# A change to a kernel

A Trainium2 kernel in raw Bass. Each change is traced through the code before it is run; then its result is given, and at the end why.

## The inputs

From the reference program:

~~~python
kernel_name = 'mk_xattn_seq_d1_seqx_r2_3ba68d'
~~~

The reference program's inputs, by name, type and shape:

~~~text
x: float32 [2, 2048, 512]
ctx_1024: float32 [2, 154, 512]
mask_BxS2_ik0: int32 [2, 154]
L0_xattn_ln0_w: float32 [512]
L0_xattn_ln0_b: float32 [512]
L0_xattn_qkv_w: float32 [1536, 512]
L0_xattn_sa_proj_w: float32 [512, 512]
L0_xattn_ln1_w: float32 [512]
L0_xattn_ln1_b: float32 [512]
L0_xattn_q_w: float32 [512, 512]
L0_xattn_k_w: float32 [512, 512]
L0_xattn_v_w: float32 [512, 512]
L0_xattn_ca_proj_w: float32 [512, 512]
L0_xattn_ln2_w: float32 [512]
L0_xattn_ln2_b: float32 [512]
L0_xattn_fc1_w: float32 [2048, 512]
L0_xattn_fc1_b: float32 [2048]
L0_xattn_fc2_w: float32 [512, 2048]
L0_xattn_fc2_b: float32 [512]
~~~

## The kernel

This version passes the check below. Parts that the changes do not touch are left out, as marked.

~~~python
import math
from contextlib import ExitStack
import concourse.bass as bass
from concourse import mybir
P = 128
ALU = mybir.AluOpType
ACT = mybir.ActivationFunctionType
F32 = mybir.dt.float32
F32R = mybir.dt.float32r
I32 = mybir.dt.int32
AX_X = mybir.AxisListType.X
HEAD_DIM = 32
HEADS_PER_GROUP = P // HEAD_DIM
TOK = 512
SUB = TOK // P
EPS = 1e-5
MASK_BIAS = -10000.0
class Memory:
# ... lines 19 to 23 left out
        self.nc.all_engine_barrier()
    def sbuf(self, name, shape, dtype=F32):
        return self.stack.enter_context(self.nc.sbuf_tensor(f"{self.phase}_{name}", shape, dtype))
    def psum(self, name, shape):
        return self.stack.enter_context(self.nc.psum_tensor(f"{self.phase}_{name}", shape, F32))
    def sem(self, name):
        self.sems.append(self.nc.alloc_semaphore(f"{self.phase}_{name}"))
        return self.sems[-1]
def wait_alone(eng, sem, value, passed):
    eng.wait_ge(sem, value)
    eng.sem_inc(passed, 1)
def product(nc, out, left, right, first, last):
    (left_high, left_low), (right_high, right_low) = left, right
    nc.tensor.matmul(out, left_high, right_high, start=first, stop=False)
    nc.tensor.matmul(out, left_high, right_low, start=False, stop=False)
    return nc.tensor.matmul(out, left_low, right_high, start=False, stop=last)
def make_identity(nc, pool, identity, ident_done):
    nc.gpsimd.memset(identity[:], 0.0).then_inc(ident_done, 1)
    pool.wait_ge(ident_done, 1)
    nc.gpsimd.affine_select(out=identity[:], in_=identity[:], compare_op=ALU.not_equal, fill=1.0, base=0,
                            pattern=[[-1, P]], channel_multiplier=1).then_inc(ident_done, 1)
def token_phase(nc, name, x_in, ln_w, ln_b, attn=None, proj_w=None, x_out=None, v_w=None, v_out=None,
                qk=(), xn_out=None):
    dim = x_in.shape[1]
    tiles = x_in.shape[0] // TOK
    chunks = dim // P
    out_groups = dim // P
    n_v = SUB if v_w is not None else 0
    n_qk = len(qk) * out_groups
    n_out = n_v + n_qk
    n_early = n_out - out_groups if n_out > out_groups else n_out // 2
    slots = 4
    weights = ([proj_w] if proj_w is not None else []) + ([v_w] if v_w is not None else []) + [w for w, _ in qk]
    i_proj = 0
    i_v = 1 if proj_w is not None else 0
    i_qk = i_v + (1 if v_w is not None else 0)
    with ExitStack() as stack:
        m = Memory(nc, stack, name)
        w_raw = m.sbuf("w_raw", [P, 2, chunks, dim])
        w_high = m.sbuf("w_high", [P, len(weights), chunks, dim], F32R) if weights else None
        w_low = m.sbuf("w_low", [P, len(weights), chunks, dim], F32R) if weights else None
        gain = m.sbuf("gain", [P, chunks])
        shift = m.sbuf("shift", [P, chunks])
        identity = m.sbuf("identity", [P, P])
        x = m.sbuf("x", [P, 2, SUB, dim])
        stats = m.sbuf("stats", [P, SUB, 6])
        moments = m.sbuf("moments", [P, SUB, 2])
        var = m.sbuf("var", [P, SUB])
        rstd = m.sbuf("rstd", [P, SUB])
        minus_half = m.sbuf("minus_half", [P, SUB])
        xn = m.sbuf("xn", [P, 2, SUB, dim])
        xt = m.sbuf("xt", [P, chunks, TOK])
        xt_high = m.sbuf("xt_high", [P, 2, chunks, TOK], F32R)
        xt_low = m.sbuf("xt_low", [P, 2, chunks, TOK], F32R)
        if attn is not None:
            a_raw = m.sbuf("a_raw", [P, 2, chunks, TOK])
            a_high = m.sbuf("a_high", [P, 2, chunks, TOK], F32R)
            a_low = m.sbuf("a_low", [P, 2, chunks, TOK], F32R)
        if n_qk:
            r_high = m.sbuf("r_high", [P, slots, TOK], F32R)
# ... lines 84 to 91 stand in the diff
        ln_loaded = m.sem("ln_loaded")
        ident_done = m.sem("ident_done")
        waits_passed = m.sem("waits_passed")
        x_loaded = [m.sem(f"x_loaded{u}") for u in range(2)]
        a_loaded = [m.sem(f"a_loaded{u}") for u in range(2)]
        a_high_done = m.sem("a_high_done")
        a_ready = m.sem("a_ready")
        x_stored = [m.sem(f"x_stored{u}") for u in range(2)]
        proj_done = m.sem("proj_done")
        x_ready = m.sem("x_ready")
        stats_done = m.sem("stats_done")
        moments_done = m.sem("moments_done")
        var_done = m.sem("var_done")
        rstd_done = m.sem("rstd_done")
        xn_ready = m.sem("xn_ready")
        turn_done = m.sem("turn_done")
        xt_done = m.sem("xt_done")
        xt_high_done = m.sem("xt_high_done")
        xt_ready = m.sem("xt_ready")
        xt_stored = [m.sem(f"xt_stored{u}") for u in range(2)]
        result_done = m.sem("result_done")
        high_done = m.sem("high_done")
        result_read = m.sem("result_read")
        stored = [m.sem(f"stored{k}") for k in range(slots)]
        v_stored = [m.sem(f"v_stored{s}") for s in range(SUB)]
        x_view = x_in.rearrange("(t s p) d -> t p s d", p=P, s=SUB)
        with nc.Block() as block:
            @block.sync
            def _(sp):
                def load_attn(t, u):
                    sp.dma_start(a_raw[:, u], attn.rearrange("(c p) t -> p c t", p=P)[:, :, bass.ds(t * TOK, TOK)]
                                 ).then_inc(a_loaded[u], 16)
                def load_x(t, u):
                    sp.dma_start(x[:, u], x_view[t]).then_inc(x_loaded[u], 16)
                if attn is not None:
                    load_attn(0, 0)
                load_x(0, 0)
                sp.dma_start(gain[:], ln_w).then_inc(ln_loaded, 16)
                sp.dma_start(shift[:], ln_b).then_inc(ln_loaded, 16)
                for k, w in enumerate(weights):
                    if k >= 2:
                        sp.wait_ge(w_ready, k - 1)
                    sp.dma_start(w_raw[:, k % 2], w.rearrange("(c p) n -> p c n", p=P)).then_inc(w_loaded[k % 2], 16)
                if attn is not None:
                    load_attn(1, 1)
                load_x(1, 1)
                def store_results(t, u, items):
                    for n in items:
                        wait_alone(sp, result_read, t * n_out + n + 1, waits_passed)
                        if n < n_v:
                            sp.dma_start(v_out[bass.ds(t * TOK + n * P, P), :], v_sb[:, n]).then_inc(v_stored[n], 16)
                        else:
                            k = n - n_v
                            to, group = qk[k // out_groups][1], k % out_groups
# ... lines 146 to 155 stand in the diff
                            x_stored[u], 16)
                    if xn_out is not None:
                        wait_alone(sp, xt_ready, chunks * (t + 1), waits_passed)
                        for part, src in ((0, xt_high), (1, xt_low)):
                            sp.dma_start(xn_out[part].rearrange("(c p) t -> p c t", p=P)[:, :, bass.ds(t * TOK, TOK)],
                                         src[:, u].bitcast(F32)).then_inc(xt_stored[u], 16)
                    if reload:
                        wait_alone(sp, xn_ready, SUB * (t + 1), waits_passed)
# ... lines 164 to 175 stand in the diff
                    if xn_out is not None:
                        sp.wait_ge(xt_stored[u], 32 * tiles // 2)
                for k in range(slots if n_qk else 0):
                    sp.wait_ge(stored[k], 32 * tiles * (n_qk // slots))
                for s in range(n_v):
                    sp.wait_ge(v_stored[s], 16 * tiles)
            @block.gpsimd
            def _(pool):
                make_identity(nc, pool, identity, ident_done)
                nc.gpsimd.memset(minus_half[:], -0.5).then_inc(ident_done, 1)
                pool.wait_ge(ident_done, 3)
                def inverse_root(t):
                    pool.wait_ge(var_done, 2 * (t + 1))
                    nc.gpsimd.tensor_tensor(rstd[:], var[:], minus_half[:], ALU.pow).then_inc(rstd_done, 1)
                with pool.Fori(0, tiles) as t:
                    inverse_root(t)
            @block.tensor
            def _(pe):
                def w_parts(k, c, cols):
# ... lines 195 to 217 stand in the diff
                    for n in items:
                        if not (isinstance(t, int) and t == 0 and n < 4):
                            pe.wait_ge(result_read, t * n_out + n - 3)
                        for c in range(chunks):
                            if n < n_v:
                                mm = product(nc, result[:, n % 4],
                                             (xt_high[:, u, c, n * P:(n + 1) * P], xt_low[:, u, c, n * P:(n + 1) * P]),
                                             w_parts(i_v, c, slice(0, dim)), c == 0, c == chunks - 1)
                            else:
                                k = n - n_v
                                group = k % out_groups
                                mm = product(nc, result[:, n % 4],
# ... lines 230 to 257 stand in the diff
                    for c in range(chunks):
# ... lines 259 to 269 stand in the diff
                        if n < n_v:
                            continue
                        k = n - n_v
                        act.wait_ge(result_done, t * n_out + n + 1)
                        act.wait_ge(stored[k % slots], 32 * (t * (n_qk // slots) + k // slots))
                        nc.scalar.activation(r_high[:, k % slots], result[:, n % 4], ACT.Copy).then_inc(high_done, 1)
                def high_attn(t, u):
                    act.wait_ge(a_loaded[u], 16 * (t // 2 + 1))
                    if not (isinstance(t, int) and t < 2):
                        act.wait_ge(proj_done, SUB * (t - 1))
                    nc.scalar.activation(a_high[:, u], a_raw[:, u], ACT.Copy).then_inc(a_high_done, 1)
                if attn is not None:
                    high_attn(0, 0)
                for k in range(len(weights)):
                    act.wait_ge(w_loaded[k % 2], 16 * (k // 2 + 1))
# ... lines 285 to 295 stand in the diff
                split_turned(0, 0)
                body(0, 0, True, True)
                body(1, 1, True, True)
                with act.Fori(1, tiles // 2 - 1) as pair:
                    body(2 * pair, 0, True, True)
                    body(2 * pair + 1, 1, True, True)
                body(tiles - 2, 0, True, False)
                body(tiles - 1, 1, False, False)
            @block.vector
            def _(dve):
                def norm(t, u):
                    dve.wait_ge(x_loaded[u], 16 * (t // 2 + 1))
# ... lines 308 to 314 stand in the diff
                        if proj_w is not None:
                            dve.wait_ge(x_ready, SUB * t + s + 1)
                        return nc.vector.bn_stats(stats[:, s], x[:, u, s]).then_inc(stats_done, 1)
                    def moments_of(s):
                        nc.vector.bn_aggr(moments[:, s], stats[:, s]).then_inc(moments_done, 1)
                    def var_of(a, b):
                        dve.wait_ge(moments_done, SUB * t + b)
                        nc.vector.tensor_scalar(var[:, a:b], moments[:, a:b, 1], EPS, None, ALU.add).then_inc(var_done, 1)
                    half = SUB // 2
                    for s in range(half):
                        stats_of(s)
                    dve.wait_ge(stats_done, SUB * t + half)
                    for s in range(half, SUB):
                        stats_of(s)
                    for s in range(half):
                        moments_of(s)
                    dve.wait_ge(stats_done, SUB * (t + 1))
                    var_of(0, half)
                    for s in range(half, SUB):
                        moments_of(s)
                    var_of(half, SUB)
                    dve.wait_ge(rstd_done, t + 1)
                    for s in range(SUB):
                        nc.vector.tensor_scalar(xn[:, u, s], x[:, u, s], moments[:, s, 0:1], rstd[:, s:s + 1],
                                                ALU.subtract, ALU.mult).then_inc(xn_ready, 1)
                def low_turned(t, u):
                    for c in range(chunks):
                        dve.wait_ge(xt_high_done, chunks * t + c + 1)
                        nc.vector.tensor_tensor(xt_low[:, u, c], xt[:, c], xt_high[:, u, c].bitcast(F32),
                                                ALU.subtract).then_inc(xt_ready, 1)
                def low_parts(t, items):
                    for n in items:
                        if n < n_v:
                            dve.wait_ge(result_done, t * n_out + n + 1)
                            dve.wait_ge(v_stored[n], 16 * t)
                            nc.vector.tensor_copy(v_sb[:, n], result[:, n % 4]).then_inc(result_read, 1)
                        else:
                            k = n - n_v
                            dve.wait_ge(high_done, t * n_qk + k + 1)
                            nc.vector.tensor_tensor(r_low[:, k % slots], result[:, n % 4],
                                                    r_high[:, k % slots].bitcast(F32), ALU.subtract).then_inc(result_read, 1)
                def low_attn(t, u):
                    dve.wait_ge(a_high_done, t + 1)
# ... lines 358 to 370 stand in the diff
                for k in range(len(weights)):
                    dve.wait_ge(w_high_done, k + 1)
                    nc.vector.tensor_tensor(w_low[:, k], w_raw[:, k % 2], w_high[:, k].bitcast(F32),
                                            ALU.subtract).then_inc(w_ready, 1)
                    if k == 0:
                        norm(0, 0)
                if attn is not None:
                    low_attn(1, 1)
                low_turned(0, 0)
                body(0, 0, True, True)
                body(1, 1, True, True)
                with dve.Fori(1, tiles // 2 - 1) as pair:
                    body(2 * pair, 0, True, True)
                    body(2 * pair + 1, 1, True, True)
                body(tiles - 2, 0, True, False)
                body(tiles - 1, 1, False, False)
def order_of_work(steps, heads, n_parts, products, sums, n_sums, first_steps, item_cost):
    group_cost = 4.3
    exp_cost = 2.2
    bank_turn = 4.6
    pool_cost = 20.8
    signal = 1.2
    products, sums = list(products), list(sums)
    order = []
    clock = 0.0
    second = first = 0
    second_end = [-9.0, -9.0]
    item_read = [-9.0, -9.0]
    exp_end = []
    exp_free, pool_free = 0.0, 22.0
    sum_ready = {}
    while second < steps * heads or first < n_parts or products or sums:
        behind = first < n_parts * (second / heads / first_steps + 0.02)
        choices = []
        if second < steps * heads and first >= min(n_parts, n_parts * (second / heads / first_steps - 0.04)):
            if second // heads - 4 not in [n + of * steps for _, (_, n, of) in products]:
                choices.append((second_end[-2] + bank_turn, 0, "second"))
        if first < n_parts and behind:
            choices.append((item_read[-2] + signal if first % 2 == 0 else 0.0, 1, "first"))
        if products:
            step, (_, n, of) = products[0]
            if second >= step * heads and (of == -1 or len(exp_end) >= heads * (n + 1)):
                late = second >= (step - 1) * heads + 6
                choices.append((exp_end[heads * (n + 1) - 1] + signal if of == 0 else 0.0, 0.5 if late else 2, "product"))
        if sums:
            step, (_, n, of) = sums[0]
            if second >= step * heads and of == -1:
                choices.append(((22.0 if n == n_sums - 1 else 4.0) + signal, 2.5, "sum"))
            elif second >= step * heads and n in sum_ready:
                choices.append((sum_ready[n] + signal, 2.5, "sum"))
        if not choices:
            choices = [(0.0, 0, "first" if first < n_parts else "product" if products else "sum")]
        ready = [choice for choice in choices if choice[0] <= clock]
        start, _, what = min(ready, key=lambda choice: choice[1]) if ready else min(choices)
        clock = max(clock, start)
        if what == "second":
            order.append(("second", second, 0))
            clock += 1
            second_end.append(clock)
            exp_free = max(exp_free + 0.2, clock + 0.9) + exp_cost
# ... lines 431 to 441 left out
        else:
            order.append((products if what == "product" else sums).pop(0)[1])
            clock += group_cost
    return order
def attention_phase(nc, name, q_t, k_t, v, out, keys, tiles_per_stage, mask_rows=None):
# ... lines 447 to 457 left out
    masked = mask_rows is not None
# ... lines 459 to 478 left out
    n_turned = n_max if n_max <= 32 else P
# ... lines 480 to 534 left out
    for job, n in position.items():
# ... lines 536 to 545 left out
        for j, tiles in enumerate(sets):
            if what == "second" and number == heads * (steps - n_k + tiles[-1]) + heads - 1:
                traffic.append((n, "k", j, of))
            if what == "weigh" and number == steps - n_k + tiles[-1]:
# ... lines 550 to 552 left out
    with ExitStack() as stack:
# ... lines 554 to 558 left out
        v_sb = m.sbuf("v_sb", [P, n_k, P])
# ... lines 560 to 564 left out
        row_max = m.sbuf("row_max", [P, n_turned])
# ... lines 566 to 571 left out
        first = m.psum("first", [P, 2, item_banks * TOK])
        second = m.psum("second", [P, 2, TOK])
        weighted = m.psum("weighted", [P, n_acc, TOK])
        total = m.psum("total", [P, n_acc, TOK])
# ... lines 576 to 586 left out
        turned = m.sem("turned")
# ... lines 588 to 598 left out
        waits_passed = m.sem("waits_passed")
        def ge(eng, sem, value, alone=False):
            if isinstance(value, int) and value <= 0:
                return
            if alone and not isinstance(value, int):
                wait_alone(eng, sem, value, waits_passed)
# ... lines 605 to 608 left out
        with nc.Block() as block:
            @block.sync
            def _(sp):
                def stacked(dst, src, parts, rows, cols, sem):
                    for j, part in enumerate(parts):
                        sp.dma_start(dst[j * HEAD_DIM:(j + 1) * HEAD_DIM].bitcast(F32),
                                     src[part, rows, cols].rearrange("(a d) t -> d a t", d=HEAD_DIM)).then_inc(sem, 16)
# ... lines 616 to 635 left out
                def load_v(g, j):
                    b, group = group_of(g)
                    k0, n = sets[j][0], len(sets[j])
                    sp.dma_start(v_sb[0:width, k0:k0 + n],
# ... lines 640 to 644 left out
                def load_q_hold(i, h):
                    group, cols = query_slice(i)
                    a, n = head_sets[h][0], len(head_sets[h])
                    stacked(q_hold[:, a:a + n], q_t, (0, 1, 0), bass.ds(group * P + a * HEAD_DIM, n * HEAD_DIM), cols,
                            q_hold_loaded[h])
                def load_q_move(i):
                    group, cols = query_slice(i)
                    stacked(q_move[:, i % 2], q_t, (0, 1, 0), bass.ds(group * P, P), cols, q_move_loaded)
# ... lines 653 to 657 left out
                def store_out(i, r):
                    n = i * r_tiles + r
                    ge(sp, mean_done, n + 1, alone=True)
                    group, cols = query_slice(i, r, TOK)
                    sp.dma_start(out[bass.ds(group * P, P), cols], mean[:, r % n_acc]).then_inc(out_stored[r % n_acc], 16)
                def stage(i, g, qt):
                    first_one = isinstance(i, int) and i == 0
                    last = isinstance(i, int) and i == stages - 1
                    last2 = isinstance(i, int) and i >= stages - 2
                    new_next = (qt + 1) % stages_per_group == 0 and not last
                    new_after = (qt + 2) % stages_per_group == 0 and not last2
                    after = (i + 2) // stages_per_group if isinstance(i, int) or stages_per_group == 1 else g + 1
# ... lines 670 to 709 left out
                with sp.Fori(peel, groups - 2) as g:
# ... lines 711 to 721 left out
            def _(pool):
# ... lines 723 to 726 left out
                def add_pairs(i):
                    for p in range(n_sums):
# ... lines 729 to 731 left out
                        nc.gpsimd.tensor_tensor(pair_sum[0:width, p % 2], expo[0:width, t % p_slots],
                                                expo[0:width, (t + 1) % p_slots], ALU.add).then_inc(pair_done, 1)
                add_pairs(0)
                with pool.Fori(1, stages) as i:
                    add_pairs(i)
            @block.tensor
            def _(pe):
                def first_pass(i, part):
# ... lines 740 to 747 left out
                    if long:
                        mm = nc.tensor.matmul(first[:, n % 2, half * TOK:(half + 1) * TOK],
# ... lines 750 to 752 left out
                    else:
                        mm = nc.tensor.matmul(first[:, n % 2, half * keys:(half + 1) * keys],
                                              q_hold[0:score_rows, a, (s + half) * P:(s + half + 1) * P],
                                              k_move[0:score_rows, a], start=True, stop=True)
                    if half == 1:
                        mm.then_inc(first_done, 1)
                def turn_max(i):
                    ge(pe, row_max_done, i + 1)
                    nc.tensor.transpose(first[0:n_turned, 0, 0:P], row_max[:], identity[:]).then_inc(turned, 1)
                def second_pass(i, n):
                    t, a = n // heads, n % heads
                    r, k = t // n_k, t % n_k
                    if a == 0 and r == 0:
                        for j, tiles in enumerate(sets):
                            if k == tiles[0]:
# ... lines 768 to 775 left out
                def weigh(i, t):
                    r, k = t // n_k, t % n_k
                    if r == 0:
                        for j, tiles in enumerate(sets):
                            if k == tiles[0]:
# ... lines 781 to 784 left out
                    for a in range(heads):
                        cols = slice(a * HEAD_DIM, (a + 1) * HEAD_DIM)
                        mm = nc.tensor.matmul(weighted[cols, r % n_acc], v_sb[0:width, k, cols],
                                              expo[0:width, t % p_slots, a], start=k == 0, stop=k == n_k - 1)
                    mm.then_inc(weighted_done, 1)
                def add_up(i, p):
# ... lines 791 to 794 left out
                    for a in range(heads):
                        cols = slice(a * HEAD_DIM, (a + 1) * HEAD_DIM)
                        mm = nc.tensor.matmul(total[cols, r % n_acc], ones[0:width], pair_sum[0:width, p % 2, a],
                                              start=k == 0, stop=k == sums_per_tile - 1)
                    mm.then_inc(total_done, 1)
# ... lines 800 to 819 left out
                with pe.Fori(1, stages - 1) as i:
# ... lines 821 to 828 left out
            def _(act):
# ... lines 830 to 838 left out
                def take_weighted(i, r):
# ... lines 840 to 842 left out
                    nc.scalar.activation(unscaled[:], weighted[:, r % n_acc], ACT.Copy).then_inc(weighted_read, 1)
                def take_total(i, r):
# ... lines 845 to 847 left out
                    nc.scalar.activation(sums[:], total[:, r % n_acc], ACT.Copy).then_inc(sums_read, 1)
# ... lines 849 to 859 left out
                with act.Fori(1, stages) as i:
# ... lines 861 to 863 left out
            def _(dve):
# ... lines 865 to 871 left out
                def maxima(i, n):
# ... lines 873 to 880 left out
                    else:
                        if n == 0:
                            ge(dve, turned, i)
# ... lines 884 to 887 left out
                def split_max(i):
                    if long:
                        ge(dve, first_read, n_reads * i + n_items)
                        ge(dve, turned, i)
                        nc.vector.tensor_reduce(row_max[:, 0:n_max], part_max[:], AX_X, ALU.max).then_inc(row_max_done, 1)
                    ge(dve, max_loaded, 32 * i)
                    ge(dve, turned, i + 1)
# ... lines 895 to 898 left out
                def divide(i, r, part):
                    n = i * r_tiles + r
                    if part < 2:
                        ge(dve, sums_read, n + 1)
                        ge(dve, mean_done, n)
                        cols = slice(part * (TOK // 2), (part + 1) * (TOK // 2))
                        nc.vector.reciprocal(inverse[:, cols], sums[:, cols]).then_inc(inverse_done, 1)
# ... lines 906 to 930 left out
                with dve.Fori(1, stages - 1) as i:
# ... lines 932 to 937 left out
def context_phase(nc, ctx_t, mask, k_w, v_w, k_t, v, mask_rows):
    dim, keys = ctx_t.shape
    batches, batch_keys = mask.shape
    chunks = dim // P
# ... lines 942 to 944 left out
    with ExitStack() as stack:
# ... lines 946 to 954 left out
        v_sb = m.sbuf("v_sb", [P, pieces, dim])
        mask_raw = m.sbuf("mask_raw", [batches, batch_keys], I32)
        bias = m.sbuf("bias", [batches, batch_keys])
        bias_high = m.sbuf("bias_high", [batches, batch_keys], F32R)
        bias_low = m.sbuf("bias_low", [batches, batch_keys], F32R)
        result = m.psum("result", [P, 4 + pieces, TOK])
# ... lines 961 to 963 left out
        high_done = m.sem("high_done")
# ... lines 965 to 970 left out
        with nc.Block() as block:
            @block.sync
            def _(sp):
# ... lines 974 to 984 left out
                for n in range(pieces):
                    sp.wait_ge(result_ready, chunks + n + 1)
                    sp.dma_start(v[n * piece:(n + 1) * piece, :], v_sb[0:piece, n]).then_inc(stored, 16)
                sp.wait_ge(stored, 16 * (2 + 2 * chunks + pieces))
            @block.scalar
            def _(act):
                act.wait_ge(c_loaded, 16)
                nc.scalar.activation(c_high[:], c_raw[:], ACT.Copy).then_inc(high_done, 1)
                for k in range(2):
                    act.wait_ge(w_loaded[k], 16)
                    nc.scalar.activation(w_high[:, k], raw[:, k], ACT.Copy).then_inc(high_done, 1)
                for g in range(chunks):
                    act.wait_ge(product_done, g + 1)
                    nc.scalar.activation(k_high[:, g], result[:, g, 0:keys], ACT.Copy).then_inc(k_high_done, 1)
            @block.vector
            def _(dve):
                dve.wait_ge(high_done, 1)
                nc.vector.tensor_tensor(c_low[:], c_raw[:], c_high[:].bitcast(F32), ALU.subtract).then_inc(split_done, 1)
                for k in range(2):
                    dve.wait_ge(high_done, k + 2)
# ... lines 1005 to 1007 left out
                nc.vector.tensor_scalar(bias[:], mask_raw[:], -1.0, 1.0, ALU.mult, ALU.add).then_inc(bias_done, 1)
                dve.wait_ge(bias_done, 1)
                nc.vector.tensor_scalar(bias[:], bias[:], MASK_BIAS * math.sqrt(HEAD_DIM), None,
                                        ALU.mult).then_inc(bias_done, 1)
                dve.wait_ge(bias_done, 2)
                nc.vector.tensor_copy(bias_high[:], bias[:]).then_inc(bias_done, 1)
                dve.wait_ge(bias_done, 3)
                nc.vector.tensor_tensor(bias_low[:], bias[:], bias_high[:].bitcast(F32), ALU.subtract).then_inc(bias_done, 1)
                for g in range(chunks):
                    dve.wait_ge(k_high_done, g + 1)
                    nc.vector.tensor_tensor(k_low[:, g], result[:, g, 0:keys], k_high[:, g].bitcast(F32),
                                            ALU.subtract).then_inc(result_ready, 1)
                for n in range(pieces):
                    dve.wait_ge(product_done, chunks + n + 1)
                    nc.vector.tensor_copy(v_sb[0:piece, n], result[0:piece, chunks + n]).then_inc(result_ready, 1)
            @block.tensor
            def _(pe):
                pe.wait_ge(split_done, 2)
                for g in range(chunks):
                    for c in range(chunks):
                        cols = slice(g * P, (g + 1) * P)
                        mm = product(nc, result[:, g, 0:keys], (w_high[:, 0, c, cols], w_low[:, 0, c, cols]),
                                     (c_high[:, c], c_low[:, c]), c == 0, c == chunks - 1)
                    mm.then_inc(product_done, 1)
                pe.wait_ge(split_done, 3)
                for n in range(pieces):
                    for c in range(chunks):
                        cols = slice(n * piece, (n + 1) * piece)
                        mm = product(nc, result[0:piece, chunks + n], (c_high[:, c, cols], c_low[:, c, cols]),
                                     (w_high[:, 1, c], w_low[:, 1, c]), c == 0, c == chunks - 1)
                    mm.then_inc(product_done, 1)
def mlp_phase(nc, x_in, xn, w1, b1, w2, b2, out):
    dim, hidden = w1.shape
    tiles = x_in.shape[0] // TOK
    chunks = dim // P
# ... lines 1043 to 1047 left out
    slots = 2
    with ExitStack() as stack:
# ... lines 1050 to 1057 left out
        xt_high = m.sbuf("xt_high", [P, 2, chunks, TOK], F32R)
# ... lines 1059 to 1061 left out
        h_high = m.sbuf("h_high", [P, slots, TOK], F32R)
        h_low = m.sbuf("h_low", [P, slots, TOK], F32R)
        hidden_sum = m.psum("hidden_sum", [P, ring, TOK])
        out_sum = m.psum("out_sum", [P, SUB, TOK])
        w_loaded = [m.sem(f"w_loaded{k}") for k in range(2)]
        w_high_done = m.sem("w_high_done")
        w_ready = m.sem("w_ready")
# ... lines 1069 to 1079 left out
        waits_passed = m.sem("waits_passed")
        def in_sums(eng, body):
            body(0, 0)
            body(1, 1)
            with eng.Fori(1, tiles // 2 - 1) as pair:
                body(2 * pair, 0)
                body(2 * pair + 1, 1)
            body(tiles - 2, 0)
            body(tiles - 1, 1)
        with nc.Block() as block:
            @block.sync
            def _(sp):
                x_view = x_in.rearrange("(t s p) d -> t p s d", p=P, s=SUB)
                out_view = out.rearrange("(t s p) d -> t p s d", p=P, s=SUB)
                def load(t, u):
                    for part, to in ((0, xt_high), (1, xt_low)):
# ... lines 1096 to 1098 left out
                def load_set(k):
                    j = k // 2
                    if k >= 2:
                        sp.wait_ge(w_ready, k - 1)
# ... lines 1103 to 1114 left out
                def traffic(t, u):
                    wait_alone(sp, out_done, SUB * (t + 1), waits_passed)
                    sp.dma_start(out_view[t], x[:, u]).then_inc(stored[u], 16)
                    if not (isinstance(t, int) and t >= tiles - 2):
                        wait_alone(sp, stored[u], 16 * (t // 2 + 1), waits_passed)
                        load(t + 2, u)
                in_sums(sp, traffic)
                for u in range(2):
                    sp.wait_ge(stored[u], 16 * tiles // 2)
            @block.tensor
            def _(pe):
                def first_product(t, u, j):
                    if j == 0:
                        pe.wait_ge(xn_loaded[u], 32 * (t // 2 + 1))
                    if isinstance(t, int) and t == 0 and j % per_set == 0:
                        pe.wait_ge(w_ready, 2 * (j // per_set) + 1)
                    if not (isinstance(t, int) and t == 0 and j < ring):
                        pe.wait_ge(gelu_done, steps * t + j - ring + 1)
                    cols = slice(j % per_set * P, (j % per_set + 1) * P)
                    for c in range(chunks):
                        mm = product(nc, hidden_sum[:, j % ring],
                                     (w1_high[:, j // per_set, c, cols], w1_low[:, j // per_set, c, cols]),
                                     (xt_high[:, u, c], xt_low[:, u, c]), c == 0, c == chunks - 1)
                    mm.then_inc(hidden_done, 1)
                def second_product(t, j):
                    if isinstance(t, int) and t == 0 and j % per_set == 0:
                        pe.wait_ge(w_ready, 2 * (j // per_set) + 2)
                    pe.wait_ge(h_ready, steps * t + j + 1)
                    for s in range(SUB):
                        if j == 0 and not (isinstance(t, int) and t == 0):
                            pe.wait_ge(out_done, SUB * (t - 1) + s + 1)
                        cols = slice(s * P, (s + 1) * P)
                        mm = product(nc, out_sum[:, s], (h_high[:, j % slots, cols], h_low[:, j % slots, cols]),
                                     (w2_high[:, j // per_set, j % per_set], w2_low[:, j // per_set, j % per_set]),
                                     j == 0, j == steps - 1)
                    mm.then_inc(h_used, 1)
                def tile(t, u):
                    for j in range(steps):
# ... lines 1153 to 1155 left out
                        elif not (isinstance(t, int) and t == 0):
                            second_product(t - 1, steps - lag + j)
                in_sums(pe, tile)
                for j in range(steps - lag, steps):
                    second_product(tiles - 1, j)
            @block.scalar
            def _(act):
                def gelu(t, j):
                    act.wait_ge(hidden_done, steps * t + j + 1)
                    if not (isinstance(t, int) and t == 0 and j < 2):
                        act.wait_ge(h_ready, steps * t + j - 1)
                    nc.scalar.activation(h[:, j % 2], hidden_sum[:, j % ring], ACT.Gelu,
                                         bias=b1_col[:, j:j + 1]).then_inc(gelu_done, 1)
                def split_high(k):
                    act.wait_ge(w_loaded[k % 2], 16 * (k // 2 + 1))
                    to = w1_high if k % 2 == 0 else w2_high
                    nc.scalar.activation(to[:, k // 2], raw[:, k % 2], ACT.Copy).then_inc(w_high_done, 1)
# ... lines 1173 to 1180 left out
            def _(dve):
                def split_h(t, j):
                    dve.wait_ge(gelu_done, steps * t + j + 1)
                    if not (isinstance(t, int) and t == 0 and j < slots):
                        dve.wait_ge(h_used, steps * t + j - slots + 1)
                    nc.vector.tensor_copy(h_high[:, j % slots], h[:, j % 2]).then_inc(h_high_done, 1)
                    dve.wait_ge(h_high_done, steps * t + j + 1)
                    nc.vector.tensor_tensor(h_low[:, j % slots], h[:, j % 2], h_high[:, j % slots].bitcast(F32),
                                            ALU.subtract).then_inc(h_ready, 1)
                def add_bias(t, u):
                    dve.wait_ge(x_loaded[u], 16 * (t // 2 + 1))
                    for s in range(SUB):
                        nc.vector.tensor_tensor(x[:, u, s], x[:, u, s], b2_row[:], ALU.add).then_inc(bias_added, 1)
                def finish(t, u):
                    dve.wait_ge(h_used, steps * (t + 1))
                    dve.wait_ge(bias_added, SUB * (t + 1))
                    for s in range(SUB):
                        nc.vector.tensor_tensor(x[:, u, s], out_sum[:, s], x[:, u, s], ALU.add).then_inc(out_done, 1)
                def tile(t, u):
                    for j in range(steps):
                        split_h(t, j)
                        if j == lag - 1 and not (isinstance(t, int) and t == 0):
# ... lines 1203 to 1205 left out
                for k in range(2 * sets):
                    dve.wait_ge(w_high_done, k + 1)
                    high, low = (w1_high, w1_low) if k % 2 == 0 else (w2_high, w2_low)
                    nc.vector.tensor_tensor(low[:, k // 2], raw[:, k % 2], high[:, k // 2].bitcast(F32),
                                            ALU.subtract).then_inc(w_ready, 1)
                dve.wait_ge(bias_loaded, 32)
                in_sums(dve, tile)
                finish(tiles - 1, 1)
def transformer_block(nc, x, ctx_t, mask, ln0_w, ln0_b, wq, wk, wv, sa_w, ln1_w, ln1_b, cq_w, ck_w, cv_w, ca_w,
# ... lines 1215 to 1234 left out
    token_phase(nc, "mid", x, ln1_w, ln1_b, attn=self_t, proj_w=sa_w, x_out=x1, qk=[(cq_w, cq_t)])
    attention_phase(nc, "cross", cq_t, ck_t, cv, cross_t, batch_keys, 4, mask_rows)
    token_phase(nc, "late", x1, ln2_w, ln2_b, attn=cross_t, proj_w=ca_w, x_out=x2, xn_out=xn_t)
    mlp_phase(nc, x2, xn_t, fc1_w, fc1_b, fc2_w, fc2_b, out)
def kernel(**inputs):
# ... lines 1240 to 1244 left out
    def turned(a):
# ... lines 1246 to 1252 left out
    arrays = {
        "x": np.ascontiguousarray(x.reshape(batches * length, dim)),
        "ctx_t": turned(arr("ctx_1024").reshape(-1, dim)),
        "mask": np.ascontiguousarray(arr("mask_BxS2_ik0")),
        "ln0_w": columns(w["ln0_w"]), "ln0_b": columns(w["ln0_b"]),
        "wq": turned(w["qkv_w"][0:dim]), "wk": turned(w["qkv_w"][dim:2 * dim]), "wv": turned(w["qkv_w"][2 * dim:]),
        "sa_w": turned(w["sa_proj_w"]),
        "ln1_w": columns(w["ln1_w"]), "ln1_b": columns(w["ln1_b"]),
        "cq_w": turned(w["q_w"]), "ck_w": turned(w["k_w"]), "cv_w": turned(w["v_w"]), "ca_w": turned(w["ca_proj_w"]),
        "ln2_w": columns(w["ln2_w"]), "ln2_b": columns(w["ln2_b"]),
        "fc1_w": turned(w["fc1_w"]), "fc1_b": columns(w["fc1_b"]),
        "fc2_w": turned(w["fc2_w"]), "fc2_b": np.ascontiguousarray(w["fc2_b"]),
# ... lines 1265 to 1272 left out
~~~

## The check

Each version is built for the chip and then run in the instruction-level simulator with its race detector on. The run must end, and the outputs must be finite and agree with the reference within bounds. A version can fail by a data race, a semaphore race, a deadlock, NaN or inf, wrong values, a read of memory that it has not written, or a refusal by the build. The simulator fills memory that was never written with NaN and refuses most reads of bytes that still belong to an earlier tile.

## Change 1, to the kernel above

~~~diff
--- before.py
+++ after.py
@@ -84,8 +84,12 @@
             r_low = m.sbuf("r_low", [P, slots, TOK], F32R)
         if n_v:
             v_sb = m.sbuf("v_sb", [P, SUB, dim])
-        turned = m.psum("turned", [P, 4, TOK])
-        result = m.psum("result", [P, 4, TOK])
+        n_result = 4 if n_out else 0
+        n_proj = (8 - n_result) // 2 if attn is not None else 0
+        n_turned = min(chunks, 8 - n_result - n_proj)
+        projected = m.psum("projected", [P, n_proj, TOK]) if n_proj else None
+        turned = m.psum("turned", [P, n_turned, TOK])
+        result = m.psum("result", [P, n_result, TOK]) if n_result else None
         w_loaded = [m.sem(f"w_loaded{k}") for k in range(2)]
         w_high_done = m.sem("w_high_done")
         w_ready = m.sem("w_ready")
@@ -146,10 +150,7 @@
                             for part, src in ((0, r_high), (1, r_low)):
                                 sp.dma_start(to[part, group * P:(group + 1) * P, bass.ds(t * TOK, TOK)],
                                              src[:, k % slots].bitcast(F32)).then_inc(stored[k % slots], 16)
-                def tile_traffic(t, u, reload):
-                    if reload and attn is not None:
-                        wait_alone(sp, a_ready, t + 1, waits_passed)
-                        load_attn(t + 2, u)
+                def tile_traffic(t, u, reload, reload_attn):
                     if x_out is not None:
                         wait_alone(sp, x_ready, SUB * (t + 1), waits_passed)
                         sp.dma_start(x_out.rearrange("(t s p) d -> t p s d", p=P, s=SUB)[t], x[:, u]).then_inc(
@@ -164,12 +165,20 @@
                         if x_out is not None:
                             wait_alone(sp, x_stored[u], 16 * (t // 2 + 1), waits_passed)
                         load_x(t + 2, u)
+                    if reload_attn and attn is not None:
+                        wait_alone(sp, a_ready, t + 2, waits_passed)
+                        load_attn(t + 3, 1 - u)
                     store_results(t, u, range(n_out))
-                with sp.Fori(0, tiles // 2 - 1) as pair:
-                    tile_traffic(2 * pair, 0, True)
-                    tile_traffic(2 * pair + 1, 1, True)
-                tile_traffic(tiles - 2, 0, False)
-                tile_traffic(tiles - 1, 1, False)
+                if attn is not None:
+                    sp.wait_ge(a_ready, 1)
+                    load_attn(2, 0)
+                with sp.Fori(0, tiles // 2 - 2) as pair:
+                    tile_traffic(2 * pair, 0, True, True)
+                    tile_traffic(2 * pair + 1, 1, True, True)
+                tile_traffic(tiles - 4, 0, True, True)
+                tile_traffic(tiles - 3, 1, True, False)
+                tile_traffic(tiles - 2, 0, False, False)
+                tile_traffic(tiles - 1, 1, False, False)
                 for u in range(2):
                     if x_out is not None:
                         sp.wait_ge(x_stored[u], 16 * tiles // 2)
@@ -195,23 +204,23 @@
                     return w_high[:, k, c, cols], w_low[:, k, c, cols]
                 def project(t, u):
                     pe.wait_ge(a_ready, t + 1)
-                    pe.wait_ge(w_ready, i_proj + 1)
+                    if isinstance(t, int) and t == 0:
+                        pe.wait_ge(w_ready, i_proj + 1)
                     for s in range(SUB):
-                        if not (isinstance(t, int) and t == 0):
-                            pe.wait_ge(xt_high_done, chunks * (t - 1) + s + 1)
+                        if not (isinstance(t, int) and SUB * t + s - n_proj < 0):
+                            pe.wait_ge(x_ready, SUB * t + s - n_proj + 1)
                         cols = slice(s * P, (s + 1) * P)
                         for c in range(chunks):
-                            mm = product(nc, turned[:, s], (a_high[:, u, c, cols], a_low[:, u, c, cols]),
+                            mm = product(nc, projected[:, s % n_proj], (a_high[:, u, c, cols], a_low[:, u, c, cols]),
                                          w_parts(i_proj, c, slice(0, dim)), c == 0, c == chunks - 1)
                         mm.then_inc(proj_done, 1)
                 def turn(t, u):
+                    pe.wait_ge(xn_ready, SUB * (t + 1))
                     for c in range(chunks):
-                        if c == 0:
-                            pe.wait_ge(xn_ready, SUB * (t + 1))
-                        if proj_w is None and not (isinstance(t, int) and t == 0):
-                            pe.wait_ge(xt_high_done, chunks * (t - 1) + c + 1)
+                        if not (isinstance(t, int) and chunks * t + c - n_turned < 0):
+                            pe.wait_ge(xt_high_done, chunks * t + c - n_turned + 1)
                         for s in range(SUB):
-                            mm = nc.tensor.transpose(turned[:, c, s * P:(s + 1) * P],
+                            mm = nc.tensor.transpose(turned[:, c % n_turned, s * P:(s + 1) * P],
                                                      xn[:, u, s, c * P:(c + 1) * P], identity[:])
                         mm.then_inc(turn_done, 1)
                 def results(t, u, items):
@@ -230,28 +239,30 @@
                                              w_parts(i_qk + k // out_groups, c, slice(group * P, (group + 1) * P)),
                                              (xt_high[:, u, c], xt_low[:, u, c]), c == 0, c == chunks - 1)
                         mm.then_inc(result_done, 1)
-                def body(t, u, has_next):
-                    if has_next and proj_w is not None:
-                        project(t + 1, 1 - u)
+                def body(t, u, has_next, has_second):
                     if n_out:
                         pe.wait_ge(xt_ready, chunks * (t + 1))
                         if isinstance(t, int) and t == 0:
                             pe.wait_ge(w_ready, len(weights))
                         results(t, u, range(n_early))
+                    if has_second and attn is not None:
+                        project(t + 2, u)
                     if has_next:
                         turn(t + 1, 1 - u)
                     results(t, u, range(n_early, n_out))
                 pe.wait_ge(ident_done, 2)
-                if proj_w is not None:
+                if attn is not None:
                     project(0, 0)
                 turn(0, 0)
-                body(0, 0, True)
-                body(1, 1, True)
+                if attn is not None:
+                    project(1, 1)
+                body(0, 0, True, True)
+                body(1, 1, True, True)
                 with pe.Fori(1, tiles // 2 - 1) as pair:
-                    body(2 * pair, 0, True)
-                    body(2 * pair + 1, 1, True)
-                body(tiles - 2, 0, True)
-                body(tiles - 1, 1, False)
+                    body(2 * pair, 0, True, True)
+                    body(2 * pair + 1, 1, True, True)
+                body(tiles - 2, 0, True, False)
+                body(tiles - 1, 1, False, False)
             @block.scalar
             def _(act):
                 def split_turned(t, u):
@@ -259,11 +270,11 @@
                         act.wait_ge(turn_done, chunks * t + c + 1)
                         if not (isinstance(t, int) and t == 0):
                             act.wait_ge(xt_ready, chunks * (t - 1) + c + 1)
-                        nc.scalar.activation(xt[:, c], turned[:, c], ACT.Identity, bias=shift[:, c:c + 1],
+                        nc.scalar.activation(xt[:, c], turned[:, c % n_turned], ACT.Identity, bias=shift[:, c:c + 1],
                                              scale=gain[:, c:c + 1]).then_inc(xt_done, 1)
                         if xn_out is not None and not (isinstance(t, int) and t < 2):
                             act.wait_ge(xt_stored[u], 32 * (t // 2))
-                        nc.scalar.activation(xt_high[:, u, c], turned[:, c], ACT.Identity, bias=shift[:, c:c + 1],
+                        nc.scalar.activation(xt_high[:, u, c], turned[:, c % n_turned], ACT.Identity, bias=shift[:, c:c + 1],
                                              scale=gain[:, c:c + 1]).then_inc(xt_high_done, 1)
                 def high_parts(t, items):
                     for n in items:
@@ -285,11 +296,11 @@
                     nc.scalar.activation(w_high[:, k], w_raw[:, k % 2], ACT.Copy).then_inc(w_high_done, 1)
                 act.wait_ge(ln_loaded, 32)
                 def body(t, u, has_next, has_second):
+                    if has_second and attn is not None:
+                        high_attn(t + 2, u)
                     high_parts(t, range(n_early))
                     if has_next:
                         split_turned(t + 1, 1 - u)
-                    if has_second and attn is not None:
-                        high_attn(t + 2, u)
                     high_parts(t, range(n_early, n_out))
                 if attn is not None:
                     high_attn(1, 1)
@@ -308,7 +319,7 @@
                     for s in range(SUB):
                         if proj_w is not None:
                             dve.wait_ge(proj_done, SUB * t + s + 1)
-                            nc.vector.tensor_tensor(x[:, u, s], turned[:, s], x[:, u, s], ALU.add).then_inc(x_ready, 1)
+                            nc.vector.tensor_tensor(x[:, u, s], projected[:, s % n_proj], x[:, u, s], ALU.add).then_inc(x_ready, 1)
                     if not (isinstance(t, int) and t == 0):
                         dve.wait_ge(xn_ready, SUB * t)
                     def stats_of(s):
@@ -358,13 +369,13 @@
                     nc.vector.tensor_tensor(a_low[:, u], a_raw[:, u], a_high[:, u].bitcast(F32), ALU.subtract).then_inc(
                         a_ready, 1)
                 def body(t, u, has_next, has_second):
+                    if has_second and attn is not None:
+                        low_attn(t + 2, u)
                     if has_next:
                         norm(t + 1, 1 - u)
                     low_parts(t, range(n_early))
                     if has_next:
                         low_turned(t + 1, 1 - u)
-                    if has_second and attn is not None:
-                        low_attn(t + 2, u)
                     low_parts(t, range(n_early, n_out))
                 if attn is not None:
                     low_attn(0, 0)
~~~

### Trace

1. The diff, in order.
   - PSUM: `turned` [P,4,TOK] and `result` [P,4,TOK] become `projected` [P,n_proj,TOK], `turned` [P,n_turned,TOK] and `result` [P,n_result,TOK].
   - SP `tile_traffic`: the reload of `a_raw` moves one tile earlier. It now loads t+3 into 1-u after `a_ready` t+2, with an extra `load_attn(2, 0)` first and the last four tiles peeled.
   - PE `project`: writes `projected[:, s % n_proj]`, gated on `x_ready`; the `w_ready` wait stays only at t=0.
   - PE `turn`: uses `c % n_turned`, gated on `xt_high_done`.
   - PE `body`: projects t+2 instead of t+1, after the early results and before `turn(t + 1)`. `project(1, 1)` is added to the prologue.
   - ACT: reads `turned[:, c % n_turned]`; `high_attn(t + 2)` moves to the head of the body.
   - DVE: the residual add reads `projected`; `low_attn(t + 2)` moves to the head of the body.

2. Sizes. `product(nc, result[:, n % 4], ..., w_parts(i_v, c, slice(0, dim)), ...)` writes dim columns into a TOK-wide bank, which fits dim = 512, chunks = 4, out_groups = 4.
   - A phase with v and no `attn` has n_out > 0, so n_result = 4, n_proj = 0, n_turned = 4: 8 banks.
   - "mid" has `qk=[(cq_w, cq_t)]`: n_out = 4, n_early = 2, n_result = 4, n_proj = (8-4)//2 = 2, n_turned = min(4, 2) = 2: 8 banks.
   - "late" has n_out = 0: n_result = 0, n_proj = 4, n_turned = 4, `result` None. Its loops over items are empty, so `None` is never indexed.
   - Each slot is 512 fp32, one 2 KiB bank, and the Trainium skill gives 8 banks per partition. Space closes.

3. Does the earlier reload of `a_raw` overwrite live data? `load_attn(t + 3, 1 - u)` waits for `a_ready` t+2, which is `low_attn(t+1)` finished in slot 1-u. That one waited for `a_high_done` t+2, so ACT's read is over too. At t=0 it loads tile 3 into slot 1 after `a_ready` 2. The prologue loads tile 2 after `a_ready` 1. With loads 0, 1, 2, then 3 up to tiles-1 (t = tiles-4), each tile is loaded once. The `a_ready` waits close this.

4. Are `a_high` and `a_low` safe? `high_attn(2, 0)` has `act.wait_ge(proj_done, SUB * (t - 1))`, i.e. 4, so project(0) is over. `low_attn(2, 0)` waits for `a_high_done` 3, which follows it. Closed by the `proj_done` line.

5. PE prologue in "mid".
   - `project(0, 0)`: s=0 and s=1 go unguarded. s=2 waits for `x_ready` 1 and s=3 for `x_ready` 2. DVE runs `norm(0, 0)` after `w_low` of k=0; it takes `proj_done` 1 and 2 and adds, so these are met. All four adds bring `x_ready` to 4.
   - `turn(0, 0)`: c=2 waits for `xt_high_done` 1, c=3 for 2. ACT `split_turned(0, 0)` supplies both after its weight loop and `high_attn(1, 1)`.
   - `project(1, 1)`: s=0 waits for `x_ready` 3 and s=1 for 4, already there. s=2 waits for 5 and s=3 for 6. These come from `norm(1, 1)` in DVE's `body(0, 0)`.

6. Can DVE reach `norm(1, 1)`? Before it stand `low_turned(0, 0)`, which needs `turn(0, 0)`, already ahead of `project(1, 1)` on PE, and `low_attn(2, 0)`. The latter needs ACT's `high_attn(2, 0)`: `a_loaded[0]` 32 from SP's early load and `proj_done` 4. Both are available. `norm(1, 1)` adds s=0 and s=1 (`x_ready` 5, 6), PE fills s=2 and s=3, DVE adds them, and `x_ready` reaches 8. The prologue does not stall.

7. PE `body(0, 0)` in "mid": `xt_ready` 4 and the early results 0, 1, then `project(2, 0)`. `a_ready` 3 is there from `low_attn(2, 0)`. The guard is `pe.wait_ge(x_ready, SUB * t + s - n_proj + 1)`:
   - s=0: 8+0-2+1 = 7, met by norm(1).
   - s=1: 8, met by norm(1).
   - s=2: 9.
   - s=3: 10.

   Who makes `x_ready` 9? Only the add with `projected` in `norm` increments it, and each norm gives four. The ninth is the s=0 add of `norm(2, 0)`, which DVE runs in `body(1, 1)`.

8. Can DVE get from `norm(1, 1)` to `norm(2, 0)` while PE waits at s=2? The rest of DVE `body(0, 0)` is `low_parts(t, range(n_early))`, `low_turned(t + 1, 1 - u)`, `low_parts` late.
   - The early parts need `high_done` 1, 2, which ACT makes from results PE already issued.
   - `low_turned(1, 1)` begins with `dve.wait_ge(xt_high_done, chunks * t + c + 1)` = 5.
   - `xt_high_done` 5 comes from ACT `split_turned(1, 1)`, which waits for `turn_done` 5.
   - `turn_done` 5 comes from PE `turn(1, 1)`, which stands after `project(2, 0)` in PE's `body`.

   So PE waits for DVE's norm(2), DVE waits for ACT, and ACT waits for a transpose behind PE's own blocked wait. PE matmuls run in program order; the Trainium skill's reorder window only pulls weight loads forward, so `turn(1, 1)` cannot overtake.

9. Could the cycle be only apparent? No other engine increments `x_ready`; SP and DVE only wait on it or on its successors. The stall does not depend on dim: out_groups > 0 gives n_result = 4 and n_proj = 2, and SUB is 4. It does not depend on timing either, since every wait in the circle is mandatory.

10. "late" has n_proj = 4: project(2) waits for 8+s-4+1 = 5 to 8, all from norm(1), which DVE reaches before `low_turned(1, 1)`. That phase would run. The phase without `attn` has n_turned = 4, and its guard chunks·t+c-4+1 equals the old chunks·(t-1)+c+1; it also runs.

11. Bank reuse in `turn` with n_turned = 2: transposing c=2 waits for `xt_high_done` ≥ chunks·t+1. ACT reads slot 0 first for `xt` and last for `xt_high`. The wait on the second read covers the first, because ScalarE is a strict FIFO and both reads are on it. At t=1, c=0 waits for 4+0-2+1 = 3, the release of slot 0 by c=2 of tile 0. No overwrite arises.

12. Other removals: dropping `w_ready` for t>0 is harmless, since PE already waited for it at t=0 and the weights are not rewritten. Reads of `projected` follow `proj_done`, and rewrites follow the matching `x_ready`.

13. Weighing: memory accesses stay ordered, and the earlier phases can run. In "mid", the two-slot ring cannot hold a whole projected tile ahead of `turn(t + 1)`. PE stops at `project(2, 0)`, s=2, waiting for `x_ready` 9, on every schedule. The forecast is a hang in the "mid" token phase, before any output is complete.

Verdict before the run: it deadlocks (chance of passing: 3 in 100).

### Result

The version deadlocked.

~~~text
DeadlockException: Deadlock detected!
simulate(): machine quiescent with 48 timeline(s) still parked — deadlock:
  core 0 I-6379: parked on SemWait { wait: SyncWait { sync_type: semaphore, id: 130, ant_name: Some("mid_result_read"), wait_mode: sem_ge_reg, wait_value: None, wait_reg: Some("SP_tmp_6376") }, receive_overhead_ns: 0 }
  core 0 I-6609: parked on SemWait { wait: SyncWait { sync_type: semaphore, id: 119, ant_name: Some("mid_var_done"), wait_mode: sem_ge_reg, wait_value: None, wait_reg: Some("Pool_tmp_6606") }, receive_overhead_ns: 35 }
  core 0 I-6793: parked on SemWait { wait: SyncWait { sync_type: semaphore, id: 116, ant_name: Some("mid_x_ready"), wait_mode: sem_ge_imm, wait_value: Some(9), wait_reg: None }, receive_overhead_ns: 29 }
~~~

## Trying a fix

Steps 7 and 8 found this: `mid_x_ready` parked at 9 is `project(2, 0)`, s=2, ahead of `turn(1, 1)`. Only three of the 48 parked timelines are shown. Products beyond `n_proj` must follow `turn` and the late results; the first `n_proj` may stay early.

~~~diff
--- before.py
+++ after.py
@@ -203,9 +203,9 @@
                 def w_parts(k, c, cols):
                     return w_high[:, k, c, cols], w_low[:, k, c, cols]
-                def project(t, u):
+                def project(t, u, subs=range(SUB)):
                     pe.wait_ge(a_ready, t + 1)
                     if isinstance(t, int) and t == 0:
                         pe.wait_ge(w_ready, i_proj + 1)
-                    for s in range(SUB):
+                    for s in subs:
                         if not (isinstance(t, int) and SUB * t + s - n_proj < 0):
                             pe.wait_ge(x_ready, SUB * t + s - n_proj + 1)
@@ -247,8 +247,10 @@
                         results(t, u, range(n_early))
                     if has_second and attn is not None:
-                        project(t + 2, u)
+                        project(t + 2, u, range(n_proj))
                     if has_next:
                         turn(t + 1, 1 - u)
                     results(t, u, range(n_early, n_out))
+                    if has_second and attn is not None and n_proj < SUB:
+                        project(t + 2, u, range(n_proj, SUB))
                 pe.wait_ge(ident_done, 2)
                 if attn is not None:
~~~

Before `turn(1, 1)` only `x_ready` 7 and 8 are needed, both from `norm(1, 1)`. The wait for 9 follows the late results, so DVE can finish its body, run `low_attn(3, 1)` and reach `norm(2, 0)`; `proj_done` 8 is already there. The order of `proj_done` is unchanged, and "late" with `n_proj` 4 gets no second call. PSUM stays at 8 banks. The remaining risk is a hazard in left-out lines or a race that the deadlock hid. Chance of passing: 87 in 100.

The patched version passed the check.

The pass confirms that "mid" completes with `project(t + 2, u)` split at `n_proj`, and that "late" runs with its single early call; the patched version was not run on a chip. The patch cures the fault. It gives up part of the change in "mid": the products s=2 and s=3 are no longer issued ahead of `turn(t + 1, 1 - u)`. No other printed place needs the same repair.

## Why change 1 failed

The deciding rule comes from the code: a wait cannot be met by work queued behind it. A chip would hang too (not run). The Trainium skill's page on TensorE says that matmuls stay in program order and only LDWEIGHTS is pulled ahead; its hang page names unsatisfiable waits as a cause.

Before the change `project(t + 1)` waited on `xt_high_done` of tile t, whose transposes PE had already issued.

The trace in hindsight. The forecast before the run was right, and by the real cause. Steps 7 and 8 decided it.

Step 9 has a false clause: "SP and DVE only wait on it or on its successors". DVE's residual add in `norm` makes every `x_ready` increment, as step 7 itself says, and after the change PE waits on it too. The circle is unaffected.

The failing run stopped in "mid", so it did not test step 10's claim about "late". The patched version passed with `n_proj` 4 and `n_turned` 4 in that phase. No second fault showed.

To carry over. When a producer is moved ahead of other jobs on the same queue, compute the largest count its ring guard asks for before those jobs, and check that the consumer can reach that count without the output of any of them. Here the largest count is 10 (s=3), two adds more than the 8 that the two earlier norms give; PE already parks at 9 (s=2).
